# A change to a kernel

A Trainium2 kernel in raw Bass. Each change is traced through the code before it is run; then its result is given, and at the end why.

## The inputs

From the reference program:

~~~python
kernel_name = 'mk_vit_tower_d1_tok_img512_r4_7d5888'
~~~

The reference program's inputs, by name, type and shape:

~~~text
x: float32 [64, 3, 64, 64]
L0_tok_W: float32 [128, 768]
L0_tok_b: float32 [128]
L0_attn_Wq: float32 [128, 128]
L0_attn_bq: float32 [128]
L0_attn_Wk: float32 [128, 128]
L0_attn_bk: float32 [128]
L0_attn_Wv: float32 [128, 128]
L0_attn_bv: float32 [128]
L0_attn_Wo: float32 [128, 128]
L0_attn_bo: float32 [128]
L0_ffn_ln_g: float32 [128]
L0_ffn_ln_b: float32 [128]
L0_ffn_w_r: float32 [8, 128]
L0_ffn_b_r: float32 [8]
L0_ffn_W1: float32 [8, 128, 512]
L0_ffn_b1: float32 [8, 512]
L0_ffn_W2: float32 [8, 512, 128]
L0_ffn_b2: float32 [8, 128]
~~~

## The kernel

This version passes the check below.

~~~python
from contextlib import ExitStack
import concourse.bass as bass
from concourse import mybir
BATCH, CHANNELS, IMG, PATCH, D = 64, 3, 64, 16, 128
SEQ = (IMG // PATCH) ** 2
TOKENS = BATCH * SEQ
PATCH_DIM = CHANNELS * PATCH * PATCH
HEADS = 8
DH = D // HEADS
EXPERTS, HID = 8, 512
EPS = 1e-5
SCALE = 1.0 / float(D) ** 0.5
P = 128
KC = PATCH_DIM // P
FC = HID // P
GROUPS = TOKENS // P
HALVES = 2
HG = GROUPS // HALVES
HT = TOKENS // HALVES
IPG = P // SEQ
HI = BATCH // HALVES
QKV_BANKS = ((3, 4, 5), (6, 7, 0))
SLOT_BANKS = (5, 6)
HID_BANKS = (7, 1)
OUT_BANKS = (3, 4)
TILES = (2 * HT - EXPERTS) // P + EXPERTS
ROUND = 3
ROUNDS = TILES // ROUND
assert ROUNDS * ROUND == TILES
MAX_TILES = HT // P
W2_AT, B1_AT = HID, 2 * HID
BUNDLE = B1_AT + FC
RING = 2 * ROUND
BIAS_BANKS = (0, 2)
Q_SHARE = 5
P_SHARE = (5, 5)
CONSTS = 8
ROUTE_BANKS = (7, 2)
NMIN = 96
def vit_tower(nc, x_t, w_tok, w_attn, rows, cols, w_router, b_router, w1, b1, w2, b2, sorted_x, sorted_y, out):
    fp32, bf16, i32 = mybir.dt.float32, mybir.dt.bfloat16, mybir.dt.int32
    ALU = mybir.AluOpType
    ACT = mybir.ActivationFunctionType
    AX = mybir.AxisListType.X
    with ExitStack() as ctx:
        def sb(name, shape, dt=fp32):
            return ctx.enter_context(nc.sbuf_tensor(name, shape, dt))
        def sem(name):
            return ctx.enter_context(nc.semaphore(name))
        x_sb = sb("x_sb", [P, GROUPS * KC * P])
        patches_sb = x_sb[:].rearrange("p (g c t) -> p g c t", c=KC, t=P)
        slots_sb = x_sb[:, 0:HALVES * TILES * D].rearrange("p (n t d) -> p n t d", n=HALVES, d=D)
        wtok_sb = sb("wtok_sb", [P, KC, D])
        wqkvo = sb("wqkvo", [P, 4, D])
        rows_sb = sb("rows_sb", [P, 3, D])
        cols_sb = sb("cols_sb", [P, 4])
        wr_sb = sb("wr_sb", [P, EXPERTS])
        br_sb = sb("br_sb", [P, EXPERTS])
        experts = sb("experts", [P, EXPERTS * BUNDLE])
        bundle = experts[:].rearrange("p (e w) -> p e w", w=BUNDLE)
        b2_blk = sb("b2_blk", [HG * EXPERTS, HG, D])
        ident = sb("ident", [P, P])
        mask16 = sb("mask16", [P, IPG])
        pick = sb("pick", [P, EXPERTS])
        below = sb("below", [P, P], bf16)
        ones = sb("ones", [P, P], bf16)
        full = sb("full", [P, MAX_TILES])
        tile_no = sb("tile_no", [P, TILES])
        ones8 = sb("ones8", [P, EXPERTS])
        zeros = sb("zeros", [P, D])
        h_sb = sb("h_sb", [P, GROUPS, D])
        hbo_sb = sb("hbo_sb", [P, GROUPS, D])
        z_sb = sb("z_sb", [P, GROUPS, D])
        n_sb = sb("n_sb", [P, GROUPS, D])
        acc = hbo_sb
        y_t = sb("y_t", [P, HALVES, HT])
        q_t = sb("q_t", [P, HALVES, HT])
        k_t = sb("k_t", [P, HALVES, HT])
        spread = sb("spread", [P, HALVES, HI * HEADS * SEQ])
        q_bd = spread[:].rearrange("p n (i h s) -> p n i h s", h=HEADS, s=SEQ)
        p_bd = spread[:].rearrange("p n (g h i s) -> p n g h i s", h=HEADS, i=IPG, s=SEQ)
        v_sb = sb("v_sb", [P, HALVES * HG * HEADS * D])
        v_pad = v_sb[:].rearrange("p (n g h d) -> p n g h d", g=HG, h=HEADS, d=D)
        y_rows = v_sb[:, 0:HALVES * TILES * D]
        y_sb = y_rows.rearrange("p (n t d) -> p n t d", t=TILES, d=D)
        back = v_sb[:, HALVES * TILES * D:HALVES * (TILES + 2 * HG) * D].rearrange(
            "p (n k g d) -> p n k g d", k=2, g=HG, d=D)
        e_sb = sb("e_sb", [P, HALVES, HI, SEQ])
        pt_sb = sb("pt_sb", [P, HALVES, HG * HEADS, SEQ])
        att_t = q_t
        hh_t = y_t
        slots_t = sb("slots_t", [P, 2, ROUND * P])
        hid = sb("hid", [P, 2, FC, P])
        wbuf = sb("wbuf", [P, RING, BUNDLE])
        st6 = sb("st6", [P, HG, 6])
        mv = sb("mv", [P, HG, 2])
        var = sb("var", [P, 2, HG])
        work = sb("work", [P, 2, HG])
        rstd = sb("rstd", [P, 2, HG])
        mx = sb("mx", [P, HALVES, HI])
        sm = sb("sm", [P, HALVES, HI])
        rs = sb("rs", [P, HALVES, HI])
        lg = sb("lg", [P, HG, EXPERTS])
        t8 = sb("t8", [P, HG, EXPERTS])
        oh = sb("oh", [P, HALVES, 2, HG, EXPERTS])
        top = sb("top", [P, HALVES, 2, HG])
        tmax = sb("tmax", [P, HG])
        gd = sb("gd", [P, HALVES, HG])
        th = sb("th", [P, HALVES, HG])
        gate = sb("gate", [P, HALVES, 2, HG])
        lg2 = sb("lg2", [P, HALVES, HG, EXPERTS])
        G = sb("G", [P, HALVES, HG, EXPERTS])
        g_t = sb("g_t", [HG * EXPERTS, HALVES, P])
        pick2 = sb("pick2", [P, HG, EXPERTS])
        before = sb("before", [P, HALVES, HG + 1, EXPERTS])
        before_bf = sb("before_bf", [P, HALVES, EXPERTS], bf16)
        more = sb("more", [P, EXPERTS, MAX_TILES])
        ntile = sb("ntile", [P, EXPERTS])
        tile_end = sb("tile_end", [P, EXPERTS])
        slot0 = sb("slot0", [P, EXPERTS])
        slot = sb("slot", [P, HG, EXPERTS])
        chosen = sb("chosen", [P, 2, HG, EXPERTS])
        dest_f = sb("dest_f", [P, 2, HG])
        dest = sb("dest", [P, HALVES, 2, HG], i32)
        ended = sb("ended", [P, TILES, EXPERTS])
        tile_f = sb("tile_f", [P, TILES])
        tile_expert = sb("tile_expert", [P, HALVES, TILES], i32)
        bank = [ctx.enter_context(nc.psum_tensor(f"bank{i}", [P, HT], fp32)) for i in range(8)]
        def spread_out(half, i):
            return p_bd[:, half, :, :, i].rearrange("p g h s -> p (g h) s")
        def v_diagonal(half, j):
            rows_ = v_pad[:, half, j].rearrange("p h d -> p (h d)")
            return bass.AP(tensor=rows_.tensor, offset=rows_.offset, ap=[rows_.ap[0], [D + DH, HEADS], [1, DH]])
        s_x = [sem(f"s_x{g}") for g in range(GROUPS)]
        s_w = [sem(f"s_w{e}") for e in range(EXPERTS)]
        (s_wtok, s_wattn, s_rows, s_cols, s_router) = (
            sem(n) for n in ("s_wtok", "s_wattn", "s_rows", "s_cols", "s_router"))
        (s_const, s_pool, s_vzero, s_dve) = (sem(n) for n in ("s_const", "s_pool", "s_vzero", "s_dve"))
        (s_patch, s_h, s_hbo, s_norm, s_tr, s_yt) = (
            sem(n) for n in ("s_patch", "s_h", "s_hbo", "s_norm", "s_tr", "s_yt"))
        (s_qkv, s_qt, s_kt, s_vp, s_qbd, s_qbda, s_sc, s_sub, s_exp, s_p) = (
            sem(n) for n in ("s_qkv", "s_qt", "s_kt", "s_vp", "s_qbd", "s_qbda", "s_sc", "s_sub", "s_exp", "s_p"))
        (s_pT, s_ptc, s_pbd, s_pbda, s_pv, s_at, s_o, s_z) = (
            sem(n) for n in ("s_pT", "s_ptc", "s_pbd", "s_pbda", "s_pv", "s_at", "s_o", "s_z"))
        (s_hht, s_lg, s_gdiff, s_th, s_counts, s_rank, s_dest, s_texp, s_hz) = (
            sem(n) for n in ("s_hht", "s_lg", "s_gdiff", "s_th", "s_counts", "s_rank", "s_dest", "s_texp", "s_hz"))
        s_clear = [sem(f"s_clear{n}") for n in range(HALVES)]
        s_scatter = [sem(f"s_scatter{n}") for n in range(HALVES)]
        s_slots = [[sem(f"s_slots{n}_{k}") for k in range(2)] for n in range(HALVES)]
        s_stored = [sem(f"s_stored{n}") for n in range(HALVES)]
        s_back = [[sem(f"s_back{n}_{j}") for j in range(HG)] for n in range(HALVES)]
        (s_st, s_slt, s_wcopy, s_hid, s_gelu, s_y, s_yo, s_acc, s_out) = (
            sem(n) for n in ("s_st", "s_slt", "s_wcopy", "s_hid", "s_gelu", "s_y", "s_yo", "s_acc", "s_out"))
        (s_b2zero, s_b2, s_G, s_gT, s_gtc, s_b2y, s_accb) = (
            sem(n) for n in ("s_b2zero", "s_b2", "s_G", "s_gT", "s_gtc", "s_b2y", "s_accb"))
        tile_row = tile_expert[0:1].rearrange("p n t -> p (n t)")
        block = ctx.enter_context(nc.Block())
        @block.sync
        def _(sp):
            sp.dma_start(wtok_sb[:], w_tok).then_inc(s_wtok, 16)
            for g in range(GROUPS):
                sp.dma_start(patches_sb[:, g], x_t[:, g]).then_inc(s_x[g], 16)
                if g == HG - 1:
                    sp.dma_start(wqkvo[:], w_attn).then_inc(s_wattn, 16)
            sp.wait_ge(s_vzero, 3)
            for half in range(HALVES):
                sp.dma_start(sorted_x[half].rearrange("(t p) d -> p t d", p=P),
                             zeros[:].unsqueeze(1).to_broadcast([P, TILES, D])).then_inc(s_clear[half], 16)
            sp.wait_ge(s_b2zero, 1)
            for j in range(HG):
                sp.dma_start(b2_blk[j * EXPERTS:(j + 1) * EXPERTS, j], b2).then_inc(s_b2, 16)
            for e in range(EXPERTS):
                sp.dma_start(bundle[:, e, 0:HID], w1[:, e]).then_inc(s_w[e], 16)
                sp.dma_start(bundle[:, e, W2_AT:W2_AT + HID], w2[:, e]).then_inc(s_w[e], 16)
                sp.dma_start(bundle[:, e, B1_AT:B1_AT + FC], b1[:, e]).then_inc(s_w[e], 16)
            def load_slots(half):
                sp.wait_ge(s_scatter[half], 16 * 2 * HG)
                tiles = sorted_x[half].rearrange("(t p) d -> p t d", p=P)
                sp.dma_start(slots_sb[:, half, 0:ROUND], tiles[:, 0:ROUND]).then_inc(s_slots[half][0], 16)
                sp.dma_start(slots_sb[:, half, ROUND:TILES], tiles[:, ROUND:TILES]).then_inc(s_slots[half][1], 16)
            def store_tiles(half, r):
                sp.wait_ge(s_yo, half * TILES + ROUND * (r + 1))
                tiles = sorted_y[half].rearrange("(t p) d -> p t d", p=P)
                at = slice(r * ROUND, (r + 1) * ROUND)
                sp.dma_start(tiles[:, at], y_sb[:, half, at]).then_inc(s_stored[half], 16)
            load_slots(0)
            store_tiles(0, 0)
            store_tiles(0, 1)
            load_slots(1)
            for r in range(2, ROUNDS):
                store_tiles(0, r)
            for r in range(ROUNDS):
                store_tiles(1, r)
            for half in range(HALVES):
                for j in range(HG):
                    g = half * HG + j
                    sp.wait_ge(s_acc, 2 * (g + 1))
                    sp.dma_start(out[:, g], acc[:, g]).then_inc(s_out, 16)
            sp.wait_ge(s_out, 16 * GROUPS)
        @block.gpsimd
        def _(pool):
            nc.gpsimd.memset(ident[:], 0.0).then_inc(s_pool, 1)
            nc.gpsimd.memset(mask16[:], 1.0).then_inc(s_pool, 1)
            nc.gpsimd.memset(ones[:], 1.0).then_inc(s_pool, 1)
            nc.gpsimd.memset(ones8[:], 1.0).then_inc(s_const, 1)
            nc.gpsimd.memset(before[:, :, 0], 0.0).then_inc(s_const, 1)
            nc.gpsimd.iota(pick[:], pattern=[[-1, EXPERTS]], base=EXPERTS, channel_multiplier=0,
                           allow_small_or_imprecise_dtypes=True).then_inc(s_const, 1)
            nc.gpsimd.iota(full[:], pattern=[[P, MAX_TILES]], base=0, channel_multiplier=0,
                           allow_small_or_imprecise_dtypes=True).then_inc(s_const, 1)
            nc.gpsimd.iota(tile_no[:], pattern=[[1, TILES]], base=0, channel_multiplier=0,
                           allow_small_or_imprecise_dtypes=True).then_inc(s_const, 1)
            pool.wait_ge(s_pool, 3)
            nc.gpsimd.affine_select(out=ident[:], in_=ident[:], compare_op=ALU.not_equal, fill=1.0, base=0,
                                    pattern=[[-1, P]], channel_multiplier=1).then_inc(s_const, 1)
            nc.gpsimd.affine_select(out=below[:], in_=ones[:], compare_op=ALU.is_gt, fill=0.0, base=0,
                                    pattern=[[1, P]], channel_multiplier=-1).then_inc(s_const, 1)
            nc.gpsimd.affine_select(out=mask16[:], in_=mask16[:], compare_op=ALU.is_ge, fill=0.0, base=0,
                                    pattern=[[-SEQ, IPG]], channel_multiplier=1).then_inc(s_pool, 1)
            pool.wait_ge(s_pool, 4)
            nc.gpsimd.affine_select(out=mask16[:], in_=mask16[:], compare_op=ALU.is_ge, fill=0.0, base=SEQ - 1,
                                    pattern=[[SEQ, IPG]], channel_multiplier=-1).then_inc(s_const, 1)
            nc.gpsimd.memset(b2_blk[:], 0.0).then_inc(s_b2zero, 1)
            nc.gpsimd.memset(v_pad[:, 1], 0.0).then_inc(s_vzero, 1)
            pool.wait_ge(s_rows, 16)
            for half in range(HALVES):
                pool.wait_ge(s_h, half + 1)
                hs = slice(half * HG, (half + 1) * HG)
                nc.gpsimd.tensor_tensor(hbo_sb[:, hs], h_sb[:, hs], rows_sb[:, 2:3].to_broadcast([P, HG, D]),
                                        ALU.add).then_inc(s_hbo, 1)
            def scatter(half):
                pool.wait_ge(s_dest, half + 1)
                pool.wait_ge(s_clear[half], 16)
                for k in range(2):
                    for j in range(HG):
                        pool.indirect_dma_start(
                            out=sorted_x[half], out_offset=bass.IndirectOffsetOnAxis(ap=dest[:, half, k, j:j + 1], axis=0),
                            in_=n_sb[:, half * HG + j], in_offset=None).then_inc(s_scatter[half], 16)
            def base(half):
                pool.wait_ge(s_z, half + 1)
                hs = slice(half * HG, (half + 1) * HG)
                nc.gpsimd.tensor_tensor(acc[:, hs], h_sb[:, hs], z_sb[:, hs], ALU.add).then_inc(s_hz, 1)
            scatter(0)
            base(0)
            scatter(1)
            base(1)
            for half in range(HALVES):
                pool.wait_ge(s_stored[half], 16 * ROUNDS)
                for j in range(HG):
                    for k in range(2):
                        pool.indirect_dma_start(
                            out=back[:, half, k, j], out_offset=None, in_=sorted_y[half],
                            in_offset=bass.IndirectOffsetOnAxis(ap=dest[:, half, k, j:j + 1], axis=0),
                        ).then_inc(s_back[half][j], 16)
        @block.tensor
        def _(pe):
            def patches(half):
                for j in range(HG):
                    g = half * HG + j
                    pe.wait_ge(s_x[g], 16)
                    for c in range(KC):
                        last = nc.tensor.matmul(bank[half][:, j * D:(j + 1) * D], patches_sb[:, g, c], wtok_sb[:, c],
                                                start=(c == 0), stop=(c == KC - 1))
                    last.then_inc(s_patch, 1)
            def transposes(to, src, done):
                for j in range(HG):
                    last = nc.tensor.transpose(to[:, j * P:(j + 1) * P], src(j), ident[:])
                last.then_inc(done, 1)
            def qkv(half):
                q_bank, k_bank, v_bank = QKV_BANKS[half]
                pe.wait_ge(s_yt, half + 1)
                nc.tensor.matmul(bank[q_bank][:], wqkvo[:, 0], y_t[:, half], start=True, stop=True).then_inc(s_qkv, 1)
                nc.tensor.matmul(bank[k_bank][:], wqkvo[:, 1], y_t[:, half], start=True, stop=True).then_inc(s_qkv, 1)
                for j in range(HG):
                    last = nc.tensor.matmul(bank[v_bank][:, j * D:(j + 1) * D], y_t[:, half, j * P:(j + 1) * P],
                                            wqkvo[:, 2], start=True, stop=True)
                last.then_inc(s_qkv, 1)
            def scores(half):
                pe.wait_ge(s_qbd, Q_SHARE * (half + 1))
                pe.wait_ge(s_qbda, (HEADS - Q_SHARE) * (half + 1))
                pe.wait_ge(s_kt, half + 1)
                for i in range(HI):
                    at = i * SEQ
                    n = NMIN if at + NMIN <= HT else SEQ
                    last = nc.tensor.matmul(bank[1 + half][:, at:at + n], q_bd[:, half, i].rearrange("p h s -> p (h s)"),
                                            k_t[:, half, at:at + n], start=True, stop=True)
                last.then_inc(s_sc, 1)
            def weighted(half, groups):
                pe.wait_ge(s_pbd, sum(P_SHARE[:half + 1]))
                pe.wait_ge(s_pbda, IPG * (half + 1) - sum(P_SHARE[:half + 1]))
                pe.wait_ge(s_vp, half + 1)
                for j in groups:
                    for hd in range(HEADS):
                        last = nc.tensor.matmul(bank[5 + half][:, j * P:(j + 1) * P], v_pad[:, half, j, hd],
                                                p_bd[:, half, j, hd].rearrange("p i s -> p (i s)"),
                                                start=(hd == 0), stop=(hd == HEADS - 1))
                    last.then_inc(s_pv, 1)
            def project(half):
                pe.wait_ge(s_at, half + 1)
                for j in range(HG):
                    last = nc.tensor.matmul(bank[(7, 0)[half]][:, j * D:(j + 1) * D], att_t[:, half, j * P:(j + 1) * P],
                                            wqkvo[:, 3], start=True, stop=True)
                last.then_inc(s_o, 1)
            def router(half):
                pe.wait_ge(s_norm, HALVES + half + 1)
                transposes(bank[1 + half], rows_of(half), s_tr)
                pe.wait_ge(s_hht, half + 1)
                for j in range(HG):
                    last = nc.tensor.matmul(bank[ROUTE_BANKS[half]][:, j * EXPERTS:(j + 1) * EXPERTS],
                                            hh_t[:, half, j * P:(j + 1) * P], wr_sb[:], start=True, stop=True)
                last.then_inc(s_lg, 1)
            def rank(half):
                pe.wait_ge(s_counts, half + 1)
                to = bank[ROUTE_BANKS[half]]
                nc.tensor.matmul(to[:, 0:EXPERTS], below[:], before_bf[:, half], start=True, stop=True)
                nc.tensor.matmul(to[:, EXPERTS:2 * EXPERTS], ones[:], before_bf[:, half],
                                 start=True, stop=True).then_inc(s_rank, 1)
            def transpose_gates():
                for half in range(HALVES):
                    pe.wait_ge(s_G, half + 1)
                    nc.tensor.transpose(bank[BIAS_BANKS[half]][0:HG * EXPERTS, 0:P],
                                        G[:, half].rearrange("p g e -> p (g e)"), ident[:]).then_inc(s_gT, 1)
            def bias2():
                pe.wait_ge(s_b2, 16 * HG)
                for half in range(HALVES):
                    pe.wait_ge(s_gtc, half + 1)
                    nc.tensor.matmul(bank[BIAS_BANKS[half]][:], g_t[:, half], b2_blk[:].rearrange("p g d -> p (g d)"),
                                     start=True, stop=True).then_inc(s_b2y, 1)
            def slots(r):
                half, q = divmod(r, ROUNDS)
                pe.wait_ge(s_slots[half][min(q, 1)], 16)
                if r >= 2:
                    pe.wait_ge(s_slt, r - 1)
                for j in range(ROUND):
                    last = nc.tensor.transpose(bank[SLOT_BANKS[r % 2]][:, j * P:(j + 1) * P],
                                               slots_sb[:, half, q * ROUND + j], ident[:])
                last.then_inc(s_st, 1)
            def up(n):
                r, b = divmod(n, ROUND)
                if b == 0:
                    pe.wait_ge(s_slt, r + 1)
                pe.wait_ge(s_wcopy, n + 1)
                if n >= 2:
                    pe.wait_ge(s_gelu, FC * (n - 1))
                for c in range(FC):
                    last = nc.tensor.matmul(bank[HID_BANKS[n % 2]][:, c * P:(c + 1) * P], wbuf[:, n % RING, c * P:(c + 1) * P],
                                            slots_t[:, r % 2, b * P:(b + 1) * P], start=True, stop=True)
                last.then_inc(s_hid, 1)
            def down(n):
                pe.wait_ge(s_gelu, FC * (n + 1))
                if n >= 2:
                    pe.wait_ge(s_yo, n - 1)
                for c in range(FC):
                    last = nc.tensor.matmul(bank[OUT_BANKS[n % 2]][:, 0:D], hid[:, n % 2, c],
                                            wbuf[:, n % RING, W2_AT + c * D:W2_AT + (c + 1) * D],
                                            start=(c == 0), stop=(c == FC - 1))
                last.then_inc(s_y, 1)
            def rows_of(half):
                return lambda j: n_sb[:, half * HG + j]
            def weights_of(half):
                return lambda j: e_sb[:, half, j * IPG:(j + 1) * IPG].rearrange("p i s -> p (i s)")
            pe.wait_ge(s_wtok, 16)
            patches(0)
            patches(1)
            pe.wait_ge(s_const, CONSTS)
            pe.wait_ge(s_wattn, 16)
            for half in range(HALVES):
                pe.wait_ge(s_norm, half + 1)
                if half:
                    pe.wait_ge(s_yt, half)
                transposes(bank[2], rows_of(half), s_tr)
                qkv(half)
                if half == 0:
                    scores(0)
            pe.wait_ge(s_p, 1)
            transposes(bank[3], weights_of(0), s_pT)
            pe.wait_ge(s_yt, HALVES)
            scores(1)
            pe.wait_ge(s_qt, HALVES)
            weighted(0, range(0, HG // 2))
            pe.wait_ge(s_p, 2)
            transposes(bank[4], weights_of(1), s_pT)
            weighted(0, range(HG // 2, HG))
            pe.wait_ge(s_kt, HALVES)
            pe.wait_ge(s_vp, HALVES)
            project(0)
            weighted(1, range(0, HG // 2))
            pe.wait_ge(s_router, 32)
            router(0)
            weighted(1, range(HG // 2, HG))
            rank(0)
            project(1)
            router(1)
            slots(0)
            up(0)
            for n in range(1, HALVES * TILES):
                if n % ROUND == ROUND - 1 and n + 1 < HALVES * TILES:
                    slots(n // ROUND + 1)
                up(n)
                down(n - 1)
                if n == ROUND - 1:
                    rank(1)
                if n == 3 * ROUND - 1:
                    transpose_gates()
                if n == 4 * ROUND - 1:
                    bias2()
            down(HALVES * TILES - 1)
        @block.scalar
        def _(act):
            act.dma_start(rows_sb[:], rows).then_inc(s_rows, 16)
            act.dma_start(cols_sb[:], cols).then_inc(s_cols, 16)
            act.dma_start(wr_sb[:], w_router).then_inc(s_router, 16)
            act.dma_start(br_sb[:], b_router).then_inc(s_router, 16)
            act.wait_ge(s_cols, 16)
            act.wait_ge(s_const, CONSTS)
            def projections(half):
                q_bank, k_bank, _ = QKV_BANKS[half]
                act.wait_ge(s_tr, half + 1)
                nc.scalar.activation(y_t[:, half], bank[2][:], ACT.Identity).then_inc(s_yt, 1)
                act.wait_ge(s_qkv, 3 * half + 1)
                nc.scalar.activation(q_t[:, half], bank[q_bank][:], ACT.Identity, bias=cols_sb[:, 0:1]).then_inc(s_qt, 1)
                act.wait_ge(s_qkv, 3 * half + 2)
                nc.scalar.activation(k_t[:, half], bank[k_bank][:], ACT.Identity, bias=cols_sb[:, 1:2]).then_inc(s_kt, 1)
                act.wait_ge(s_qt, half + 1)
                for hd in range(Q_SHARE, HEADS):
                    nc.scalar.activation(q_bd[:, half, :, hd], q_t[:, half].rearrange("p (i s) -> p i s", s=SEQ),
                                         ACT.Copy, scale=mask16[:, hd:hd + 1]).then_inc(s_qbda, 1)
            def exponentials(half):
                act.wait_ge(s_sub, half + 1)
                nc.scalar.activation(e_sb[:, half], e_sb[:, half], ACT.Exp, scale=SCALE).then_inc(s_exp, 1)
            def spread_weights(half):
                if P_SHARE[half] == 0:
                    act.wait_ge(s_pT, half + 1)
                    nc.scalar.activation(pt_sb[:, half].rearrange("p a b -> p (a b)"), bank[3 + half][:],
                                         ACT.Identity).then_inc(s_ptc, 1)
                act.wait_ge(s_ptc, half + 1)
                for i in range(P_SHARE[half], IPG):
                    nc.scalar.activation(spread_out(half, i), pt_sb[:, half], ACT.Copy,
                                         scale=mask16[:, i:i + 1]).then_inc(s_pbda, 1)
            def attended(half):
                act.wait_ge(s_pv, HG * (half + 1))
                nc.scalar.activation(att_t[:, half], bank[5 + half][:], ACT.Identity).then_inc(s_at, 1)
            def to_router(half):
                act.wait_ge(s_tr, HALVES + half + 1)
                nc.scalar.activation(hh_t[:, half], bank[1 + half][:], ACT.Identity, scale=cols_sb[:, 2:3],
                                     bias=cols_sb[:, 3:4]).then_inc(s_hht, 1)
            projections(0)
            exponentials(0)
            projections(1)
            spread_weights(0)
            exponentials(1)
            spread_weights(1)
            attended(0)
            to_router(0)
            attended(1)
            to_router(1)
            def gate_tanh(half):
                act.wait_ge(s_gdiff, half + 1)
                nc.scalar.activation(th[:, half], gd[:, half], ACT.Tanh, scale=0.5).then_inc(s_th, 1)
            def copy_output(n, par):
                act.wait_ge(s_y, n + 1)
                nc.scalar.activation(y_rows[:, bass.ds(n * D, D)], bank[OUT_BANKS[par]][:, 0:D],
                                     ACT.Copy).then_inc(s_yo, 1)
            def expert_round(r, buf, first=False):
                for b in range(ROUND):
                    n = r * ROUND + b
                    par = (buf * ROUND + b) % 2
                    act.wait_ge(s_hid, n + 1)
                    for c in range(FC):
                        nc.scalar.activation(hid[:, par, c], bank[HID_BANKS[par]][:, c * P:(c + 1) * P],
                                             ACT.Gelu, bias=wbuf[:, buf * ROUND + b, B1_AT + c:B1_AT + c + 1]).then_inc(s_gelu, 1)
                    if not (first and b == 0):
                        copy_output(n - 1, 1 - par)
            expert_round(0, 0, first=True)
            expert_round(1, 1)
            gate_tanh(0)
            gate_tanh(1)
            expert_round(2, 0)
            for half in range(HALVES):
                act.wait_ge(s_gT, half + 1)
                nc.scalar.activation(g_t[:, half], bank[BIAS_BANKS[half]][0:HG * EXPERTS, 0:P],
                                     ACT.Copy).then_inc(s_gtc, 1)
            expert_round(3, 1)
            with act.Fori(2, ROUNDS) as pair:
                expert_round(2 * pair, 0)
                expert_round(2 * pair + 1, 1)
            copy_output(HALVES * TILES - 1, 1)
        @block.vector
        def _(dve):
            chain = [0]
            def link(ins):
                chain[0] += 1
                ins.then_inc(s_dve, 1)
                dve.wait_ge(s_dve, chain[0])
            def moments(src, half):
                for j in range(HG):
                    last = nc.vector.bn_stats(st6[:, j], src[:, half * HG + j])
                link(last)
                for j in range(HG):
                    last = nc.vector.bn_aggr(mv[:, j], st6[:, j])
                link(last)
            def inverse_root(v, w, y):
                link(nc.vector.tensor_scalar(y.bitcast(i32), v.bitcast(i32), -0.5, float(0x5F3759DF), ALU.mult, ALU.add))
                link(nc.vector.tensor_tensor(w, y, y, ALU.mult))
                link(nc.vector.tensor_tensor(w, w, v, ALU.mult))
                link(nc.vector.scalar_tensor_tensor(w, w, -10 / 3, w, ALU.add, ALU.mult))
                link(nc.vector.scalar_tensor_tensor(y, w, 5.0, y, ALU.add, ALU.mult))
                link(nc.vector.tensor_tensor(w, y, y, ALU.mult))
                link(nc.vector.scalar_tensor_tensor(w, w, -0.5 * 0.375 ** 3, v, ALU.mult, ALU.mult))
                link(nc.vector.scalar_tensor_tensor(y, w, 1.5 * 0.375, y, ALU.add, ALU.mult))
            def normalise(dst, src, half, scale, done):
                for j in range(HG):
                    g = half * HG + j
                    last = nc.vector.tensor_scalar(dst[:, g], src[:, g], mv[:, j, 0:1], scale[:, j:j + 1],
                                                   ALU.subtract, ALU.mult)
                last.then_inc(done, 1)
            def spread_q(half):
                dve.wait_ge(s_qt, half + 1)
                for hd in range(Q_SHARE):
                    nc.vector.tensor_scalar(q_bd[:, half, :, hd], q_t[:, half].rearrange("p (i s) -> p i s", s=SEQ),
                                            mask16[:, hd:hd + 1], None, ALU.mult).then_inc(s_qbd, 1)
            def spread_v(half):
                dve.wait_ge(s_qkv, 3 * half + 3)
                for j in range(HG):
                    nc_last = nc.vector.tensor_tensor(
                        v_diagonal(half, j), bank[QKV_BANKS[half][2]][:, j * D:(j + 1) * D].rearrange("p (h d) -> p h d", d=DH),
                        rows_sb[:, 1].rearrange("p (h d) -> p h d", d=DH), ALU.add)
                nc_last.then_inc(s_vp, 1)
            nc.vector.memset(zeros[:], 0.0).then_inc(s_vzero, 1)
            nc.vector.memset(v_pad[:, 0], 0.0).then_inc(s_vzero, 1)
            dve.wait_ge(s_rows, 16)
            for half in range(HALVES):
                hs = slice(half * HG, (half + 1) * HG)
                dve.wait_ge(s_patch, HG * (half + 1))
                nc.vector.tensor_tensor(h_sb[:, hs], bank[half][:].rearrange("p (g d) -> p g d", d=D),
                                        rows_sb[:, 0:1].to_broadcast([P, HG, D]), ALU.add).then_inc(s_h, 1)
                dve.wait_ge(s_h, half + 1)
                moments(h_sb, half)
                link(nc.vector.tensor_scalar(var[:, 0], mv[:, :, 1], EPS, None, ALU.add))
                inverse_root(var[:, 0], work[:, 0], rstd[:, 0])
                normalise(n_sb, h_sb, half, rstd[:, 0], s_norm)
            dve.wait_ge(s_const, CONSTS)
            dve.wait_ge(s_vzero, 3)
            def below_maximum(half):
                sc = bank[1 + half][:].rearrange("p (i s) -> p i s", s=SEQ)
                dve.wait_ge(s_sc, half + 1)
                link(nc.vector.tensor_reduce(mx[:, half], sc, AX, ALU.max))
                nc.vector.tensor_tensor(e_sb[:, half], sc, mx[:, half].unsqueeze(2).to_broadcast([P, HI, SEQ]),
                                        ALU.subtract).then_inc(s_sub, 1)
            def over_sum(half):
                dve.wait_ge(s_exp, half + 1)
                link(nc.vector.tensor_reduce(sm[:, half], e_sb[:, half], AX, ALU.add))
                link(nc.vector.reciprocal(rs[:, half], sm[:, half]))
                nc.vector.tensor_tensor(e_sb[:, half], e_sb[:, half], rs[:, half].unsqueeze(2).to_broadcast([P, HI, SEQ]),
                                        ALU.mult).then_inc(s_p, 1)
            def spread_weights(half):
                dve.wait_ge(s_pT, half + 1)
                nc.vector.tensor_copy(pt_sb[:, half].rearrange("p a b -> p (a b)"), bank[3 + half][:]).then_inc(s_ptc, 1)
                dve.wait_ge(s_ptc, half + 1)
                for i in range(P_SHARE[half]):
                    nc.vector.tensor_scalar(spread_out(half, i), pt_sb[:, half], mask16[:, i:i + 1], None,
                                            ALU.mult).then_inc(s_pbd, 1)
            def residual(half):
                hs = slice(half * HG, (half + 1) * HG)
                dve.wait_ge(s_hbo, half + 1)
                dve.wait_ge(s_o, half + 1)
                link(nc.vector.tensor_tensor(h_sb[:, hs], bank[(7, 0)[half]][:].rearrange("p (g d) -> p g d", d=D),
                                             hbo_sb[:, hs], ALU.add))
                moments(h_sb, half)
                link(nc.vector.tensor_scalar(var[:, 0], mv[:, :, 1], EPS, None, ALU.add))
                link(nc.vector.scalar_tensor_tensor(var[:, 1], var[:, 0], EPS, mv[:, :, 1], ALU.mult, ALU.add))
                inverse_root(var[:], work[:], rstd[:])
                dve.wait_ge(s_tr, half + 1)
                normalise(n_sb, h_sb, half, rstd[:, 1], s_norm)
                normalise(z_sb, h_sb, half, rstd[:, 0], s_z)
            def bc(small):
                return small.unsqueeze(2).to_broadcast([P, HG, EXPERTS])
            def best(half, k, logits):
                link(nc.vector.tensor_reduce(top[:, half, k], logits, AX, ALU.max))
                link(nc.vector.tensor_tensor(t8[:], logits, bc(top[:, half, k]), ALU.is_equal))
                link(nc.vector.tensor_tensor(pick2[:], t8[:], pick[:].unsqueeze(1).to_broadcast([P, HG, EXPERTS]), ALU.mult))
                link(nc.vector.tensor_reduce(tmax[:], pick2[:], AX, ALU.max))
                link(nc.vector.tensor_tensor(oh[:, half, k], pick2[:], bc(tmax[:]), ALU.is_equal))
            def choose(half):
                dve.wait_ge(s_lg, half + 1)
                link(nc.vector.tensor_tensor(
                    lg[:], bank[ROUTE_BANKS[half]][:, 0:HG * EXPERTS].rearrange("p (g e) -> p g e", e=EXPERTS),
                    br_sb[:].unsqueeze(1).to_broadcast([P, HG, EXPERTS]), ALU.add))
                best(half, 0, lg[:])
                link(nc.vector.scalar_tensor_tensor(lg2[:, half], oh[:, half, 0], -3e38, lg[:], ALU.mult, ALU.add))
                best(half, 1, lg2[:, half])
                nc.vector.tensor_tensor(gd[:, half], top[:, half, 1], top[:, half, 0], ALU.subtract).then_inc(s_gdiff, 1)
                link(nc.vector.tensor_tensor(t8[:], oh[:, half, 0], oh[:, half, 1], ALU.add))
                for j in range(HG):
                    link(nc.vector.tensor_tensor(before[:, half, j + 1], before[:, half, j], t8[:, j], ALU.add))
                nc.vector.tensor_copy(before_bf[:, half], before[:, half, HG]).then_inc(s_counts, 1)
            def place(half):
                dve.wait_ge(s_rank, half + 1)
                count = bank[ROUTE_BANKS[half]][:, EXPERTS:2 * EXPERTS]
                rank_ = bank[ROUTE_BANKS[half]][:, 0:EXPERTS]
                link(nc.vector.tensor_tensor(more[:], count.unsqueeze(2).to_broadcast([P, EXPERTS, MAX_TILES]),
                                             full[:].unsqueeze(1).to_broadcast([P, EXPERTS, MAX_TILES]), ALU.is_gt))
                link(nc.vector.tensor_reduce(ntile[:], more[:], AX, ALU.add))
                link(nc.vector.tensor_tensor_scan(tile_end[:], ones8[:], ntile[:], 0.0, ALU.mult, ALU.add))
                link(nc.vector.tensor_tensor(slot0[:], tile_end[:], ntile[:], ALU.subtract))
                link(nc.vector.scalar_tensor_tensor(slot0[:], slot0[:], float(P), rank_, ALU.mult, ALU.add))
                link(nc.vector.tensor_tensor(slot[:], before[:, half, 0:HG],
                                             slot0[:].unsqueeze(1).to_broadcast([P, HG, EXPERTS]), ALU.add))
                for k in range(2):
                    link(nc.vector.tensor_tensor(chosen[:, k], slot[:], oh[:, half, k], ALU.mult))
                link(nc.vector.tensor_reduce(dest_f[:], chosen[:], AX, ALU.add))
                nc.vector.tensor_copy(dest[:, half], dest_f[:]).then_inc(s_dest, 1)
                link(nc.vector.tensor_tensor(ended[:], tile_no[:].unsqueeze(2).to_broadcast([P, TILES, EXPERTS]),
                                             tile_end[:].unsqueeze(1).to_broadcast([P, TILES, EXPERTS]), ALU.is_ge))
                link(nc.vector.tensor_reduce(tile_f[:], ended[:], AX, ALU.add))
                nc.vector.tensor_scalar(tile_expert[:, half], tile_f[:], float(EXPERTS - 1), None,
                                        ALU.min).then_inc(s_texp, 1)
            def gates(half):
                dve.wait_ge(s_th, half + 1)
                for k in range(2):
                    link(nc.vector.tensor_scalar(gate[:, half, k], th[:, half], (-0.5, 0.5)[k], 0.5, ALU.mult, ALU.add))
                for k in range(2):
                    link(nc.vector.tensor_tensor(chosen[:, k], oh[:, half, k], bc(gate[:, half, k]), ALU.mult))
                nc.vector.tensor_tensor(G[:, half], chosen[:, 0], chosen[:, 1], ALU.add).then_inc(s_G, 1)
            def fetch(n, b, first=False):
                if not first:
                    dve.wait_ge(s_y, n - RING + 1)
                e = dve.value_load(tile_row[:, bass.ds(n, 1)], min_val=0, max_val=EXPERTS - 1)
                nc.vector.tensor_copy(wbuf[:, b], experts[:, bass.ds(e * BUNDLE, BUNDLE)]).then_inc(s_wcopy, 1)
            def transposed(r, buf):
                dve.wait_ge(s_st, r + 1)
                nc.vector.tensor_scalar(slots_t[:, buf], bank[SLOT_BANKS[buf]][:, 0:ROUND * P], cols_sb[:, 2:3],
                                        cols_sb[:, 3:4], ALU.mult, ALU.add).then_inc(s_slt, 1)
            def expert_round(r, buf):
                transposed(r, buf)
                for b in range(ROUND):
                    fetch((r + 1) * ROUND + b, (1 - buf) * ROUND + b)
            def add_bias(half):
                hs = slice(half * HG, (half + 1) * HG)
                dve.wait_ge(s_hz, half + 1)
                dve.wait_ge(s_b2y, half + 1)
                nc.vector.tensor_tensor(acc[:, hs], bank[BIAS_BANKS[half]][:].rearrange("p (g d) -> p g d", d=D),
                                        acc[:, hs], ALU.add).then_inc(s_accb, 1)
            def combine(half):
                dve.wait_ge(s_accb, half + 1)
                for j in range(HG):
                    g = half * HG + j
                    dve.wait_ge(s_back[half][j], 32)
                    for k in range(2):
                        nc.vector.scalar_tensor_tensor(acc[:, g], back[:, half, k, j], gate[:, half, k, j:j + 1],
                                                       acc[:, g], ALU.mult, ALU.add).then_inc(s_acc, 1)
                        dve.wait_ge(s_acc, 2 * g + k + 1)
            spread_q(0)
            spread_v(0)
            below_maximum(0)
            spread_q(1)
            spread_v(1)
            over_sum(0)
            spread_weights(0)
            below_maximum(1)
            over_sum(1)
            spread_weights(1)
            residual(0)
            choose(0)
            place(0)
            residual(1)
            for e in range(EXPERTS):
                dve.wait_ge(s_w[e], 48)
            dve.wait_ge(s_texp, 1)
            for n in range(RING):
                fetch(n, n, first=True)
            choose(1)
            dve.wait_ge(s_cols, 16)
            transposed(0, 0)
            place(1)
            transposed(1, 1)
            for b in range(ROUND):
                fetch(RING + b, b)
            dve.wait_ge(s_texp, 2)
            expert_round(2, 0)
            gates(0)
            gates(1)
            expert_round(3, 1)
            with dve.Fori(2, ROUNDS - 1) as pair:
                expert_round(2 * pair, 0)
                expert_round(2 * pair + 1, 1)
            add_bias(0)
            add_bias(1)
            combine(0)
            expert_round(2 * ROUNDS - 2, 0)
            transposed(2 * ROUNDS - 1, 1)
            combine(1)
def kernel(**inputs):
    import numpy as np
    import concourse.bacc as bacc
    from concourse.bass_utils import run_bass_kernel_spmd
    a = {k: np.asarray(v) for k, v in inputs.items()}
    n_side = IMG // PATCH
    x = a["x"].reshape(BATCH, CHANNELS, n_side, PATCH, n_side, PATCH).transpose(1, 3, 5, 0, 2, 4)
    x = x.reshape(KC, P, GROUPS, P).transpose(1, 2, 0, 3)
    arrays = {
        "x_t": x,
        "w_tok": a["L0_tok_W"].T.reshape(KC, P, D).transpose(1, 0, 2),
        "w_attn": np.stack([a["L0_attn_" + n] for n in ("Wq", "Wk", "Wv", "Wo")]).transpose(1, 0, 2),
        "rows": np.broadcast_to(np.stack([a["L0_tok_b"], a["L0_attn_bv"], a["L0_attn_bo"]]), (P, 3, D)),
        "cols": np.stack([a[n] for n in ("L0_attn_bq", "L0_attn_bk", "L0_ffn_ln_g", "L0_ffn_ln_b")], axis=1),
        "w_router": a["L0_ffn_w_r"].T,
        "b_router": np.broadcast_to(a["L0_ffn_b_r"], (P, EXPERTS)),
        "w1": a["L0_ffn_W1"].transpose(1, 0, 2),
        "b1": a["L0_ffn_b1"].reshape(EXPERTS, FC, P).transpose(2, 0, 1),
        "w2": a["L0_ffn_W2"].reshape(EXPERTS, FC, P, D).transpose(2, 0, 1, 3),
        "b2": a["L0_ffn_b2"],
    }
    arrays = {k: np.ascontiguousarray(v) for k, v in arrays.items()}
    nc = bacc.Bacc("TRN2", target_bir_lowering=False, num_devices=1)
    args = [nc.dram_tensor(f"in_{k}", v.shape, mybir.dt.from_np(v.dtype), kind="ExternalInput").ap()
            for k, v in arrays.items()]
    args += [[nc.dram_tensor(f"{name}{half}", (TILES * P, D), mybir.dt.float32, kind="Internal").ap()
              for half in range(HALVES)] for name in ("sorted_x", "sorted_y")]
    out = nc.dram_tensor("out_tokens", (P, GROUPS, D), mybir.dt.float32, kind="ExternalOutput").ap()
    vit_tower(nc, *args, out)
    r = run_bass_kernel_spmd(nc, [{f"in_{k}": v for k, v in arrays.items()}], core_ids=[0])
    return r.results[0]["out_tokens"].transpose(1, 0, 2).reshape(BATCH, SEQ, D)
~~~

## The check

Each version is built for the chip and then run in the instruction-level simulator with its race detector on. The run must end, and the outputs must be finite and agree with the reference within bounds. A version can fail by a data race, a semaphore race, a deadlock, NaN or inf, wrong values, a read of memory that it has not written, or a refusal by the build. The simulator fills memory that was never written with NaN and refuses most reads of bytes that still belong to an earlier tile.

## Change 1, to the kernel above

~~~diff
--- before.py
+++ after.py
@@ -285,25 +285,26 @@
                     last = nc.tensor.matmul(bank[1 + half][:, at:at + n], q_bd[:, half, i].rearrange("p h s -> p (h s)"),
                                             k_t[:, half, at:at + n], start=True, stop=True)
                 last.then_inc(s_sc, 1)
-            def weighted(half, groups):
+            def weighted(half):
                 pe.wait_ge(s_pbd, sum(P_SHARE[:half + 1]))
                 pe.wait_ge(s_pbda, IPG * (half + 1) - sum(P_SHARE[:half + 1]))
                 pe.wait_ge(s_vp, half + 1)
-                for j in groups:
+                for j in range(HG):
                     for hd in range(HEADS):
                         last = nc.tensor.matmul(bank[5 + half][:, j * P:(j + 1) * P], v_pad[:, half, j, hd],
                                                 p_bd[:, half, j, hd].rearrange("p i s -> p (i s)"),
                                                 start=(hd == 0), stop=(hd == HEADS - 1))
-                    last.then_inc(s_pv, 1)
+                last.then_inc(s_pv, 1)
             def project(half):
                 pe.wait_ge(s_at, half + 1)
                 for j in range(HG):
                     last = nc.tensor.matmul(bank[(7, 0)[half]][:, j * D:(j + 1) * D], att_t[:, half, j * P:(j + 1) * P],
                                             wqkvo[:, 3], start=True, stop=True)
                 last.then_inc(s_o, 1)
-            def router(half):
+            def router_rows(half):
                 pe.wait_ge(s_norm, HALVES + half + 1)
                 transposes(bank[1 + half], rows_of(half), s_tr)
+            def router(half):
                 pe.wait_ge(s_hht, half + 1)
                 for j in range(HG):
                     last = nc.tensor.matmul(bank[ROUTE_BANKS[half]][:, j * EXPERTS:(j + 1) * EXPERTS],
@@ -364,33 +365,28 @@
             patches(1)
             pe.wait_ge(s_const, CONSTS)
             pe.wait_ge(s_wattn, 16)
-            for half in range(HALVES):
-                pe.wait_ge(s_norm, half + 1)
-                if half:
-                    pe.wait_ge(s_yt, half)
-                transposes(bank[2], rows_of(half), s_tr)
-                qkv(half)
-                if half == 0:
-                    scores(0)
+            pe.wait_ge(s_norm, 1)
+            transposes(bank[2], rows_of(0), s_tr)
+            qkv(0)
+            pe.wait_ge(s_norm, 2)
+            pe.wait_ge(s_yt, 1)
+            transposes(bank[2], rows_of(1), s_tr)
+            scores(0)
+            qkv(1)
             pe.wait_ge(s_p, 1)
             transposes(bank[3], weights_of(0), s_pT)
-            pe.wait_ge(s_yt, HALVES)
+            weighted(0)
+            pe.wait_ge(s_kt, HALVES)
+            project(0)
             scores(1)
-            pe.wait_ge(s_qt, HALVES)
-            weighted(0, range(0, HG // 2))
+            pe.wait_ge(s_router, 32)
+            router_rows(0)
+            router(0)
+            rank(0)
             pe.wait_ge(s_p, 2)
             transposes(bank[4], weights_of(1), s_pT)
-            weighted(0, range(HG // 2, HG))
-            pe.wait_ge(s_kt, HALVES)
-            pe.wait_ge(s_vp, HALVES)
-            project(0)
-            weighted(1, range(0, HG // 2))
-            pe.wait_ge(s_router, 32)
-            router(0)
-            weighted(1, range(HG // 2, HG))
-            rank(0)
+            weighted(1)
             project(1)
-            router(1)
             slots(0)
             up(0)
             for n in range(1, HALVES * TILES):
@@ -399,10 +395,14 @@
                 up(n)
                 down(n - 1)
                 if n == ROUND - 1:
+                    router_rows(1)
+                if n == ROUND:
+                    router(1)
+                if n == 2 * ROUND:
                     rank(1)
-                if n == 3 * ROUND - 1:
+                if n == 4 * ROUND - 1:
                     transpose_gates()
-                if n == 4 * ROUND - 1:
+                if n == 5 * ROUND - 1:
                     bias2()
             down(HALVES * TILES - 1)
         @block.scalar
@@ -413,14 +413,18 @@
             act.dma_start(br_sb[:], b_router).then_inc(s_router, 16)
             act.wait_ge(s_cols, 16)
             act.wait_ge(s_const, CONSTS)
-            def projections(half):
-                q_bank, k_bank, _ = QKV_BANKS[half]
+            def rows_transposed(half):
                 act.wait_ge(s_tr, half + 1)
                 nc.scalar.activation(y_t[:, half], bank[2][:], ACT.Identity).then_inc(s_yt, 1)
+            def project_q(half):
                 act.wait_ge(s_qkv, 3 * half + 1)
-                nc.scalar.activation(q_t[:, half], bank[q_bank][:], ACT.Identity, bias=cols_sb[:, 0:1]).then_inc(s_qt, 1)
+                nc.scalar.activation(q_t[:, half], bank[QKV_BANKS[half][0]][:], ACT.Identity,
+                                     bias=cols_sb[:, 0:1]).then_inc(s_qt, 1)
+            def project_k(half):
                 act.wait_ge(s_qkv, 3 * half + 2)
-                nc.scalar.activation(k_t[:, half], bank[k_bank][:], ACT.Identity, bias=cols_sb[:, 1:2]).then_inc(s_kt, 1)
+                nc.scalar.activation(k_t[:, half], bank[QKV_BANKS[half][1]][:], ACT.Identity,
+                                     bias=cols_sb[:, 1:2]).then_inc(s_kt, 1)
+            def spread_q(half):
                 act.wait_ge(s_qt, half + 1)
                 for hd in range(Q_SHARE, HEADS):
                     nc.scalar.activation(q_bd[:, half, :, hd], q_t[:, half].rearrange("p (i s) -> p i s", s=SEQ),
@@ -438,22 +442,12 @@
                     nc.scalar.activation(spread_out(half, i), pt_sb[:, half], ACT.Copy,
                                          scale=mask16[:, i:i + 1]).then_inc(s_pbda, 1)
             def attended(half):
-                act.wait_ge(s_pv, HG * (half + 1))
+                act.wait_ge(s_pv, half + 1)
                 nc.scalar.activation(att_t[:, half], bank[5 + half][:], ACT.Identity).then_inc(s_at, 1)
             def to_router(half):
                 act.wait_ge(s_tr, HALVES + half + 1)
                 nc.scalar.activation(hh_t[:, half], bank[1 + half][:], ACT.Identity, scale=cols_sb[:, 2:3],
                                      bias=cols_sb[:, 3:4]).then_inc(s_hht, 1)
-            projections(0)
-            exponentials(0)
-            projections(1)
-            spread_weights(0)
-            exponentials(1)
-            spread_weights(1)
-            attended(0)
-            to_router(0)
-            attended(1)
-            to_router(1)
             def gate_tanh(half):
                 act.wait_ge(s_gdiff, half + 1)
                 nc.scalar.activation(th[:, half], gd[:, half], ACT.Tanh, scale=0.5).then_inc(s_th, 1)
@@ -471,16 +465,32 @@
                                              ACT.Gelu, bias=wbuf[:, buf * ROUND + b, B1_AT + c:B1_AT + c + 1]).then_inc(s_gelu, 1)
                     if not (first and b == 0):
                         copy_output(n - 1, 1 - par)
+            rows_transposed(0)
+            project_q(0)
+            project_k(0)
+            spread_q(0)
+            rows_transposed(1)
+            project_q(1)
+            exponentials(0)
+            project_k(1)
+            spread_weights(0)
+            spread_q(1)
+            attended(0)
+            to_router(0)
+            exponentials(1)
+            spread_weights(1)
+            attended(1)
             expert_round(0, 0, first=True)
+            to_router(1)
             expert_round(1, 1)
+            expert_round(2, 0)
             gate_tanh(0)
             gate_tanh(1)
-            expert_round(2, 0)
+            expert_round(3, 1)
             for half in range(HALVES):
                 act.wait_ge(s_gT, half + 1)
                 nc.scalar.activation(g_t[:, half], bank[BIAS_BANKS[half]][0:HG * EXPERTS, 0:P],
                                      ACT.Copy).then_inc(s_gtc, 1)
-            expert_round(3, 1)
             with act.Fori(2, ROUNDS) as pair:
                 expert_round(2 * pair, 0)
                 expert_round(2 * pair + 1, 1)
@@ -653,34 +663,35 @@
             spread_q(0)
             spread_v(0)
             below_maximum(0)
+            over_sum(0)
+            spread_weights(0)
             spread_q(1)
             spread_v(1)
-            over_sum(0)
-            spread_weights(0)
+            residual(0)
             below_maximum(1)
+            choose(0)
+            place(0)
             over_sum(1)
             spread_weights(1)
-            residual(0)
-            choose(0)
-            place(0)
-            residual(1)
             for e in range(EXPERTS):
                 dve.wait_ge(s_w[e], 48)
             dve.wait_ge(s_texp, 1)
             for n in range(RING):
                 fetch(n, n, first=True)
-            choose(1)
             dve.wait_ge(s_cols, 16)
             transposed(0, 0)
+            residual(1)
+            transposed(1, 1)
+            fetch(RING, 0)
+            choose(1)
+            fetch(RING + 1, 1)
             place(1)
-            transposed(1, 1)
-            for b in range(ROUND):
-                fetch(RING + b, b)
+            fetch(RING + 2, 2)
             dve.wait_ge(s_texp, 2)
             expert_round(2, 0)
+            expert_round(3, 1)
             gates(0)
             gates(1)
-            expert_round(3, 1)
             with dve.Fori(2, ROUNDS - 1) as pair:
                 expert_round(2 * pair, 0)
                 expert_round(2 * pair + 1, 1)
~~~

### Trace

1. The diff in order.
 - PE `weighted(half)`: runs all `HG` groups, with one `s_pv` increment per half; banks 5 and 6.
 - PE `router` is split into `router_rows` (waits `s_norm`, transposes to bank 1+half, `s_tr`) and `router` (waits `s_hht`, writes ROUTE bank 7 or 2, `s_lg`).
 - PE main order: both row transposes come before `scores(0)`; `weighted(0)` and `project(0)` come before `scores(1)`; half 0 routing comes before the half 1 weight transposes. The explicit `s_qt` and `s_vp` waits are gone.
 - PE loop: `router_rows(1)` at n=2, `router(1)` at n=3, `rank(1)` at n=6, `transpose_gates` at n=11, `bias2` at n=14.
 - ACT: `projections` is split and reordered; `attended` waits `s_pv` at half+1; `to_router(1)` follows round 0; the gate tanh follows round 2; the `g_t` copies follow round 3.
 - DVE: attention and routing work reordered; `residual(1)`, `choose(1)` and `place(1)` are interleaved with `transposed` and `fetch`; `gates` move after round 3.

2. Counts for `s_pv`. PE gives 1 after half 0 and 2 after half 1, and ACT waits `s_pv, half + 1`. The constants agree. The single increment is on the last matmul; the Trainium skill's TensorE page says matmuls complete in program order, so it covers all four groups.

3. Early PE banks. Transposes(1) reuse bank 2 after `s_yt` 1, which is ACT's read of the first transposes. `scores(0)` writes bank 1, whose patch result was read before `s_norm` 2, and that wait is now ahead of it. `qkv(1)` waits `s_yt` 2, then writes banks 6, 7 and 0; bank 0 was read before `s_norm` 1. No overlap here.

4. Does ACT's new order block PE or DVE? ACT runs `rows_transposed(1)`, `project_q(1)` (`s_qkv` 4), `exponentials(0)` (`s_sub` 1). PE reaches `qkv(1)` after `scores(0)`, which needs `s_qbd` 5, `s_qbda` 3 and `s_kt` 1, all issued before. DVE gives `s_sub` 1 from `below_maximum(0)`, then `over_sum(0)` needs `s_exp` 1. ACT's `spread_weights(0)` waits `s_ptc` 1 from DVE after `s_pT` 1. This chain moves.

5. `weighted(0)` writes bank 5, the v bank; `s_vp` 1 covers DVE's read. Its p_bd operand shares `spread` with q_bd, but `scores(0)` finished before `s_p` 1. `attended(0)` overwrites q_t half 0; DVE's and ACT's spreads of it were awaited by `scores(0)`. `project(0)` writes bank 7 after `s_kt` 2. All ordered.

6. Removed waits. `s_qt` 2 protected bank 6 for `weighted(1)`. Now `scores(1)` waits `s_qbda` 6, and ACT's `spread_q(1)` waits `s_qt` 2 first, so the read is covered. `s_vp` 2 protected bank 0 for `project(1)`; `weighted(1)` itself waits `s_vp, half + 1` = 2. The `s_yt` 2 wait is inside `qkv(1)`, ahead of the bank 2 write by `scores(1)`.

7. Half 0 routing. `router_rows(0)` waits `s_norm` 3, so `residual(0)` has read bank 7, and bank 1 was read before `s_p` 1. `router(0)` waits `s_hht` 1, and `rank(0)` waits `s_counts` 1 from `choose(0)`. DVE has `below_maximum(1)` before `choose(0)`; its `s_sc` 2 comes from `scores(1)`, which PE issues before `router_rows(0)`. DVE's `over_sum(1)` then gives `s_p` 2 after ACT's `exponentials(1)`. No cycle.

8. Entering the experts. `slots(0)` writes bank 5 after `s_at` 1. `up(0)` writes bank 7 after `s_wcopy` 1, which follows `place(0)`'s reads. `up(1)` writes bank 1 after `s_hht` 1. DVE makes six fetches (`s_wcopy` 6), then `transposed(0, 0)` makes `s_slt` 1.

9. PE trips n=1 and n=2. At n=2, `slots(1)` writes bank 6 after `s_at` 2, then `up(2)`, `down(1)` and `router_rows(1)`, which waits `s_norm` 4. DVE's `residual(1)` needs `s_o` 2 from `project(1)`, already issued. ACT finishes round 0 with `s_y` 2, and `to_router(1)` waits `s_tr` 4. DVE's `transposed(1, 1)` waits `s_st` 2 and raises `s_slt` to 2.

10. Trip n=3. `up(3)` is r=1, b=0 and waits `s_slt` 2: met. `down(2)` follows, then `router(1)` with `s_hht` 2 and bank 2 already read by ACT. `s_lg` becomes 2. DVE's `fetch(6, 0)` waits `s_y` 1, and `choose(1)` waits `s_lg` 2: both met. `choose(1)` raises `s_counts` to 2, and `fetch(7, 1)` waits `s_y` 2: met.

11. DVE now enters `place(1)`. Its first line is `dve.wait_ge(s_rank, half + 1)`, value 2. `s_rank` is incremented only in `rank`, and `rank(0)` gave 1. When does PE issue `rank(1)`? At `if n == 2 * ROUND`, n=6, after `up(n)` and `down(n - 1)` of the same trip.

12. PE trips 4 and 5 first. `up(4)` needs `s_wcopy` 5 and `s_gelu` 12. At n=5, `slots(2)` waits `s_slt, r - 1` = 1: met; `up(5)` needs `s_wcopy` 6: met. ACT serves round 1 with hid and copies. PE reaches n=6.

13. At n=6, `up(6)` has `divmod(6, 3)` = (2, 0). So b == 0 and `pe.wait_ge(s_slt, r + 1)` asks for 3. Who raises `s_slt` to 3? Only `transposed`: (0,0) gave 1 and (1,1) gave 2; the third call is `transposed(2, 0)` inside `expert_round(2, 0)`. In DVE's program that stands after `place(1)`, `fetch(RING + 2, 2)` and `dve.wait_ge(s_texp, 2)`.

14. PE therefore waits in `up(6)` for DVE to pass `place(1)`, while DVE waits in `place(1)` for the `rank(1)` that stands behind `up(6)` in PE's stream. Could another engine break this? ACT and Pool touch neither semaphore. ACT is held in round 2 on `s_hid` 7, sp on `s_yo` or `s_scatter[1]`, Pool on `s_dest` 2. In the earlier version `rank(1)` came at n=2, ahead of any wait for `s_slt` 3.

15. The remaining places. `transpose_gates` at n=11 and `bias2` at n=14 use banks 0 and 2 but are never reached; `gates` after DVE's round 3 likewise. The Fori bounds are unchanged. No new operand kinds appear, so no build rule is touched.

16. Weighing. The moved PSUM and SBUF accesses before n=6 each closed on a wait. The cycle between `up(6)` on `s_slt` 3 and `place(1)` on `s_rank` 2 holds on every schedule. The forecast is a run that stops with PE and DVE waiting on each other.

Verdict before the run: it deadlocks (chance of passing: 3 in 100).

### Result

The version deadlocked.

~~~text
DeadlockException: Deadlock detected!
simulate(): machine quiescent with 29 timeline(s) still parked — deadlock:
  core 0 I-100: parked on SemWait { wait: SyncWait { sync_type: semaphore, id: 182, ant_name: Some("s_yo"), wait_mode: sem_ge_imm, wait_value: Some(6), wait_reg: None }, receive_overhead_ns: 0 }
  core 0 I-1054: parked on SemWait { wait: SyncWait { sync_type: semaphore, id: 179, ant_name: Some("s_hid"), wait_mode: sem_ge_imm, wait_value: Some(7), wait_reg: None }, receive_overhead_ns: 8 }
  core 0 I-1679: parked on SemWait { wait: SyncWait { sync_type: semaphore, id: 154, ant_name: Some("s_rank"), wait_mode: sem_ge_imm, wait_value: Some(2), wait_reg: None }, receive_overhead_ns: 7 }
[cut]
~~~

## Trying a fix

Steps 13 and 14 found it. I-1679 on s_rank 2 is DVE in place(1); I-1054 on s_hid 7 is ACT awaiting up(6); I-100 on s_yo 6 is sp's second store. The message is cut before PE. Repair: put rank(1) before up(6).

~~~diff
--- before.py
+++ after.py
@@ -399,5 +399,5 @@
                 if n == ROUND:
                     router(1)
-                if n == 2 * ROUND:
+                if n == 2 * ROUND - 1:
                     rank(1)
                 if n == 4 * ROUND - 1:
~~~

At n=5, rank(1) needs s_counts 2 from choose(1), whose s_lg 2 comes from router(1) at n=3. DVE then leaves place(1) and raises s_slt to 3 for up(6). Bank 2 was read before s_counts. The later gates remain the risk: s_th follows ACT round 2, s_G precedes n=11's transposes, and s_gtc precedes bias2 at n=14. These counts close, so a pass is likely. Chance of passing: 94 in 100.

The patched version passed the check.

The run confirms that `rank(1)` ahead of `up(6)` ends the deadlock and that the later counts, `bias2` at n=14 included, close as forecast; the patched version was not run on a chip. It cures the fault. It gives up one trip of the delay that the change gave `rank(1)`: PE now waits for `s_counts` 2 in trip n=5. By the code, the call could also stand in trip n=4.

## Why change 1 failed

The deciding rule is the code's own program order and counts: a wait must not stand ahead of the call that its increment depends on. The first kernel had `rank(1)` at n=2, ahead of every wait for a third `s_slt`. A chip would hang too (not run): the Trainium skill says that MATMULs stay in program order on TensorE, only LDWEIGHTS being pulled ahead, and names unsatisfiable semaphore waits as a cause of hangs.

The trace in hindsight. Steps 11 to 14 decided it, and they hold. Step 14 left sp "on `s_yo` or `s_scatter[1]`"; the message settles `s_yo` 6, which fits five copies by ACT (n = 0 to 4), since `down(5)` follows `up(6)`. Step 15's late `transpose_gates`, `bias2` and `gates` were not reached in the failing run; the patched version keeps them where the change put them and passes, so they hid no second fault.

To carry over. When work that feeds another engine is moved later in a software-pipelined loop, list the waits that the moved call now stands behind, and check whether any of them needs an increment that comes, directly or through other engines, only after the fed engine's own wait for that work.
